# A change to a kernel

A Trainium2 kernel in Tile for eight cores. Each change is traced through the code before it is run; then its result is given, and at the end why.

## The reference

~~~python
import numpy as np
import jax
import jax.numpy as jnp
def _softmax(x, axis=-1):
    return jax.nn.softmax(x, axis=axis)
def _gelu(x):
    return jax.nn.gelu(x, approximate=True)
def _silu(x):
    return jax.nn.silu(x)
def _sigmoid(x):
    return jax.nn.sigmoid(x)
def _layernorm(x, axis=-1, eps=1e-05):
    m = jnp.mean(x, axis=axis, keepdims=True)
    v = jnp.var(x, axis=axis, keepdims=True)
    return (x - m) / jnp.sqrt(v + eps)
def _scatter_add(tgt, idx, src, axis=0):
    return tgt.at[idx].add(src)
def _segment_sum(src, seg, n):
    return jax.ops.segment_sum(src, seg, n)
kernel_name = 'mk_adj_resnorm_d2_adj_r2_3860de'
def setup_float32(seed: int=0):
    np.random.seed(seed)
    _w = jnp.asarray
    def _rec_inputs():
        import jax
        import jax.numpy as jnp
        _gk = jax.random.key(0)
        x = -0.000125 + 0.9999 * jax.random.normal(jax.random.fold_in(_gk, 1), (64, 128, 128), jnp.float32)
        _w = (1.0 + jnp.arange(128, dtype=jnp.float32)) ** (-0.5)
        _w = _w / _w.mean()
        _pij = jnp.clip(0.015625 * _w[:, None] * _w[None, :], 0.0, 1.0)
        _a = jax.random.uniform(jax.random.fold_in(_gk, 2), (128, 128)) < _pij
        _a = jnp.logical_or(_a, jnp.swapaxes(_a, -1, -2))
        _a = jnp.logical_or(_a, jnp.eye(128, dtype=bool))
        _af = _a.astype(jnp.float32)
        _af = _af * jax.random.uniform(jax.random.fold_in(_gk, 3), (128, 128), jnp.float32, 0.05, 0.000488281)
        adj = _af
        return (x, adj)
    x, adj = _rec_inputs()
    def _L0_gnn_setup():
        import jax, jax.numpy as jnp
        import numpy as np
        B, T, D, H = (64, 1024, 128, 128)
        MAX_SKIP = 4
        def _lstm_last(Wih, Whh, bih, bhh, xs):
            N, _, Hd = xs.shape
            bias = bih + bhh
            def step(carry, x_t):
                h, c = carry
                g = x_t @ Wih.T + h @ Whh.T + bias
                i, f, gg, o = jnp.split(g, 4, axis=-1)
                c = jax.nn.sigmoid(f) * c + jax.nn.sigmoid(i) * jnp.tanh(gg)
                h = jax.nn.sigmoid(o) * jnp.tanh(c)
                return ((h, c), None)
            init = (jnp.zeros((N, Hd), xs.dtype), jnp.zeros((N, Hd), xs.dtype))
            (h_last, _), _ = jax.lax.scan(step, init, jnp.swapaxes(xs, 0, 1))
            return h_last
        key = jax.random.key(0)
        ks = jax.random.split(key, 8)
        s = 0.05
        x = jax.random.normal(ks[0], (B, T, D), jnp.float32)
        adj = jax.random.uniform(ks[1], (T, T), jnp.float32) / T
        Wg0 = jax.random.normal(ks[2], (D, H), jnp.float32) * s
        bg0 = jnp.zeros((H,), jnp.float32)
        Wg1 = jax.random.normal(ks[3], (H, H), jnp.float32) * s
        bg1 = jnp.zeros((H,), jnp.float32)
        Wih = jax.random.normal(ks[4], (MAX_SKIP, 4 * H, H), jnp.float32) * s
        Whh = jax.random.normal(ks[5], (MAX_SKIP, 4 * H, H), jnp.float32) * s
        bih = jax.random.normal(ks[6], (MAX_SKIP, 4 * H), jnp.float32) * s
        bhh = jax.random.normal(ks[7], (MAX_SKIP, 4 * H), jnp.float32) * s
        return dict(x=x, adj=adj, Wg0=Wg0, bg0=bg0, Wg1=Wg1, bg1=bg1, Wih=Wih, Whh=Whh, bih=bih, bhh=bhh)
    _L0_gnn_all = _L0_gnn_setup()
    _L0_gnn_in = {k: v for k, v in _L0_gnn_all.items() if k in ('Wg0', 'bg0', 'Wg1', 'bg1', 'Wih', 'Whh', 'bih', 'bhh')}
    del _L0_gnn_all
    def _L1_gnn_setup():
        import jax, jax.numpy as jnp
        import numpy as np
        B, N, IN_DIM, OUT_DIM, H = (2, 2048, 128, 128, 4)
        HEAD_DIM = OUT_DIM // H
        EDGE_P = 0.01
        key = jax.random.key(0)
        k1, k2, k3 = jax.random.split(key, 3)
        h = jax.random.normal(k1, (B, N, IN_DIM), dtype=jnp.float32)
        W = jax.random.normal(k2, (IN_DIM, 3 * OUT_DIM), dtype=jnp.float32) / np.sqrt(IN_DIM)
        adj = (jax.random.uniform(k3, (N, N)) < EDGE_P).astype(jnp.float32)
        adj = jnp.maximum(adj, jnp.eye(N, dtype=jnp.float32))
        return {'h': h, 'W': W, 'adj': adj}
    _L1_gnn_all = _L1_gnn_setup()
    _L1_gnn_in = {k: v for k, v in _L1_gnn_all.items() if k in ('W',)}
    del _L1_gnn_all
    return {'x': x, 'adj': adj, 'L0_gnn_Wg0': _L0_gnn_in['Wg0'], 'L0_gnn_bg0': _L0_gnn_in['bg0'], 'L0_gnn_Wg1': _L0_gnn_in['Wg1'], 'L0_gnn_bg1': _L0_gnn_in['bg1'], 'L0_gnn_Wih': _L0_gnn_in['Wih'], 'L0_gnn_Whh': _L0_gnn_in['Whh'], 'L0_gnn_bih': _L0_gnn_in['bih'], 'L0_gnn_bhh': _L0_gnn_in['bhh'], 'L1_gnn_W': _L1_gnn_in['W']}
def reference_float32(x, adj, L0_gnn_Wg0, L0_gnn_bg0, L0_gnn_Wg1, L0_gnn_bg1, L0_gnn_Wih, L0_gnn_Whh, L0_gnn_bih, L0_gnn_bhh, L1_gnn_W):
    import jax
    import jax.numpy as jnp
    def _L0_gnn_ref(x, adj, Wg0, bg0, Wg1, bg1, Wih, Whh, bih, bhh):
        import jax, jax.numpy as jnp
        import numpy as np
        B, T, D, H = (64, 1024, 128, 128)
        MAX_SKIP = 4
        def _lstm_last(Wih, Whh, bih, bhh, xs):
            N, _, Hd = xs.shape
            bias = bih + bhh
            def step(carry, x_t):
                h, c = carry
                g = x_t @ Wih.T + h @ Whh.T + bias
                i, f, gg, o = jnp.split(g, 4, axis=-1)
                c = jax.nn.sigmoid(f) * c + jax.nn.sigmoid(i) * jnp.tanh(gg)
                h = jax.nn.sigmoid(o) * jnp.tanh(c)
                return ((h, c), None)
            init = (jnp.zeros((N, Hd), xs.dtype), jnp.zeros((N, Hd), xs.dtype))
            (h_last, _), _ = jax.lax.scan(step, init, jnp.swapaxes(xs, 0, 1))
            return h_last
        h = jax.nn.relu(jnp.einsum('ts,bsh->bth', adj, x @ Wg0 + bg0))
        h = jax.nn.relu(jnp.einsum('ts,bsh->bth', adj, h @ Wg1 + bg1))
        Bv, Tv, Hd = h.shape
        for p in range(1, MAX_SKIP + 1):
            nw = Tv // p
            wins = h[:, :nw * p, :].reshape(Bv * nw, p, Hd)
            last = _lstm_last(Wih[p - 1], Whh[p - 1], bih[p - 1], bhh[p - 1], wins)
            idx = jnp.arange(nw) * p + (p - 1)
            h = h.at[:, idx, :].set(last.reshape(Bv, nw, Hd))
        return h
    def _L1_gnn_ref(h, W, adj):
        import jax, jax.numpy as jnp
        import numpy as np
        B, N, IN_DIM, OUT_DIM, H = (2, 2048, 128, 128, 4)
        HEAD_DIM = OUT_DIM // H
        EDGE_P = 0.01
        Bn, Nn, _ = h.shape
        qkv = h @ W
        qkv = qkv.reshape(Bn, Nn, 3, H, HEAD_DIM).transpose(2, 0, 3, 1, 4)
        q, k, v = (qkv[0], qkv[1], qkv[2])
        mask = jnp.where(adj == 0, -jnp.inf, 0.0)
        scores = jnp.einsum('bhid,bhjd->bhij', q, k) / np.sqrt(HEAD_DIM) + mask
        attn = jax.nn.softmax(scores, axis=-1)
        out = jnp.einsum('bhij,bhjd->bhid', attn, v)
        return out.transpose(0, 2, 1, 3).reshape(Bn, Nn, OUT_DIM)
    x = _layernorm(x + _L0_gnn_ref(x, adj, L0_gnn_Wg0, L0_gnn_bg0, L0_gnn_Wg1, L0_gnn_bg1, L0_gnn_Wih, L0_gnn_Whh, L0_gnn_bih, L0_gnn_bhh), axis=-1)
    x = _layernorm(x + _L1_gnn_ref(x, L1_gnn_W, adj), axis=-1)
    return x
_drawn_inputs = setup_float32
def setup_float32(seed=0):
    import zlib
    import numpy as np
    out = dict(_drawn_inputs(seed))
    spreads = {'L0_gnn_bg0': (0.0, 0.8), 'L0_gnn_bg1': (0.0, 0.8)}
    factors = {'L0_gnn_Wg0': 8.0, 'L0_gnn_Wg1': 8.0, 'L0_gnn_Wih': 8.0, 'L0_gnn_Whh': 8.0}
    for name, (base, spread) in spreads.items():
        noise = np.random.default_rng([zlib.crc32(name.encode()), seed]).standard_normal(out[name].shape)
        drawn = base * np.exp(spread * noise) if base else spread * noise
        out[name] = jnp.asarray(drawn.astype(out[name].dtype))
    for name, factor in factors.items():
        out[name] = (out[name] * factor).astype(out[name].dtype)
    return out
def setup_inputs():
    return {k: jnp.asarray(v).astype(jnp.bfloat16) for k, v in setup_float32(0).items()}
def reference(**inputs):
    out = reference_float32(**{k: v.astype(jnp.float32) for k, v in inputs.items()})
    return jax.tree.map(lambda v: v.astype(jnp.bfloat16), out)
~~~

## The kernel

This version passes the check below.

~~~python
import numpy as np
from contextlib import ExitStack
import concourse.bass as bass
import concourse.tile as tile
from concourse import mybir
from concourse.libnrt import PhysicalAddress, get_dma_mask_from_physical, logical_to_physical_core_id
BF = mybir.dt.bfloat16
F32 = mybir.dt.float32
ACT = mybir.ActivationFunctionType
ALU = mybir.AluOpType
AX = mybir.AxisListType
NB = 8
GB = 2
NG = NB // GB
EPS = 1e-5
NEG = -1.0e30
NAT = (1, 0, 3, 2)
def input_shard_spec():
    return {"x": (("core_a", "core_b", "hbm"), None, None)}
def _targets(arm):
    r = arm.logical % 8
    dst_phys = logical_to_physical_core_id(arm.logical - r, arm.node_id_4)
    return r, dst_phys
def kernel(tc, ins, outs):
    nc = tc.nc
    x, adj = ins["x"], ins["adj"]
    Wih, Whh = ins["L0_gnn_Wih"], ins["L0_gnn_Whh"]
    bih, bhh = ins["L0_gnn_bih"], ins["L0_gnn_bhh"]
    W = ins["L1_gnn_W"]
    out = outs[0]
    es = ExitStack()
    with es:
        cst = es.enter_context(tc.tile_pool(name="cst", bufs=1))
        wk = es.enter_context(tc.tile_pool(name="wk", bufs=3))
        psL = es.enter_context(tc.tile_pool(name="psL", bufs=1, space=bass.MemoryType.PSUM))
        psM = es.enter_context(tc.tile_pool(name="psM", bufs=4, space=bass.MemoryType.PSUM))
        def mps(name, dt=F32):
            return psM.tile([128, 512 if dt == F32 else 1024], dt, name=name, tag="misc")
        adj_s = cst.tile([128, 128], BF, name="adj_s")
        nc.sync.dma_start(adj_s[:], adj[:, :])
        xn = [cst.tile([128, GB, 128], BF, name=f"xn{g}") for g in range(NG)]
        for g in range(NG):
            nc.sync.dma_start(xn[g][:], x[g * GB:(g + 1) * GB].rearrange("b t d -> t b d"))
        wg = cst.tile([128, 2, 128], BF, name="wg")
        nc.scalar.dma_start(wg[:, 0, :], ins["L0_gnn_Wg0"][:, :])
        nc.scalar.dma_start(wg[:, 1, :], ins["L0_gnn_Wg1"][:, :])
        bgb = cst.tile([128, 2, 128], BF, name="bgb")
        nc.scalar.dma_start(bgb[:, 0, :], ins["L0_gnn_bg0"][:].partition_broadcast(128))
        nc.scalar.dma_start(bgb[:, 1, :], ins["L0_gnn_bg1"][:].partition_broadcast(128))
        biasT = cst.tile([128, 4, 128], BF, name="biasT")
        nc.vector.memset(biasT[:], 0.0)
        nc.sync.dma_start(biasT[0:4], bih[:, :].rearrange("p (g h) -> g p h", g=4))
        nc.sync.dma_start(biasT[4:8], bhh[:, :].rearrange("p (g h) -> g p h", g=4))
        wihn = [cst.tile([128, 4, 128], BF, name=f"wihn{p}") for p in range(4)]
        whhn = [cst.tile([128, 4, 128], BF, name=f"whhn{p}") for p in range(4)]
        for p in range(4):
            nc.sync.dma_start(wihn[p][:], Wih[p].rearrange("(g r) d -> r g d", g=4))
            if p:
                nc.sync.dma_start(whhn[p][:], Whh[p].rearrange("(g r) d -> r g d", g=4))
        wn = cst.tile([128, 384], BF, name="wn")
        nc.sync.dma_start(wn[:], W[:, :])
        ident = cst.tile([128, 128], BF, name="ident")
        nc.gpsimd.memset(ident[:], 0.0)
        nc.gpsimd.affine_select(out=ident[:], in_=ident[:], compare_op=ALU.not_equal, fill=1.0, base=0,
                                pattern=[[-1, 128]], channel_multiplier=1)
        nident = cst.tile([128, 128], BF, name="nident")
        nc.vector.tensor_scalar(nident[:], ident[:], -1.0, None, op0=ALU.mult)
        sel = cst.tile([128, 4], BF, name="sel")
        for j in range(4):
            nc.vector.tensor_add(sel[:, j:j + 1], ident[:, NAT[j]:NAT[j] + 1], ident[:, NAT[j] + 4:NAT[j] + 5])
        hmask = cst.tile([128, 4], BF, name="hmask")
        nc.vector.tensor_reduce(hmask[:], ident[:].rearrange("p (h e) -> p h e", h=4), axis=AX.X, op=ALU.max)
        mh = cst.tile([128, 2], F32, name="mh")
        nc.vector.memset(mh[:], -0.5)
        mTz = [cst.tile([128, 128], BF, name=f"mTz{g}") for g in range(NG)]
        vaug = [cst.tile([128, GB, 4, 33], BF, name=f"vaug{g}") for g in range(NG)]
        for g in range(NG):
            nc.gpsimd.memset(mTz[g][:], 0.0)
            nc.gpsimd.memset(vaug[g][:, :, :, 32:33], 1.0)
        gath = [cst.tile([128, 8, GB * 128], BF, name=f"gath{g}") for g in range(NG)]
        for g in range(NG):
            nc.gpsimd.memset(gath[g][:], 0.0)
        adjT = cst.tile([128, 128], BF, name="adjT")
        pt = mps("padj", BF)
        nc.tensor.transpose(pt[:, :128], adj_s[:], ident[:])
        nc.vector.tensor_copy(adjT[:], pt[:, :128])
        mb = cst.tile([128, 128], BF, name="mb")
        nc.vector.tensor_scalar(mb[:], adj_s[:], 0.0, NEG, op0=ALU.is_equal, op1=ALU.mult)
        mbT = cst.tile([128, 128], BF, name="mbT")
        nc.vector.tensor_scalar(mbT[:], adjT[:], 0.0, NEG, op0=ALU.is_equal, op1=ALU.mult)
        wT = [cst.tile([128, 8, 128], BF, name=f"wT{p}") for p in range(4)]
        def prep_w(p):
            pw = mps(f"pw{p}", BF)
            nblk = 8 if p else 4
            for j in range(4):
                nc.tensor.transpose(pw[:, j * 128:(j + 1) * 128], wihn[p][:, NAT[j], :], ident[:])
                if p:
                    nc.tensor.transpose(pw[:, (4 + j) * 128:(5 + j) * 128], whhn[p][:, NAT[j], :], ident[:])
            nc.vector.tensor_copy(wT[p][:, :nblk, :], pw[:, :nblk * 128].rearrange("q (a b) -> q a b", b=128))
        hT = [cst.tile([128, GB, 128], BF, name=f"hT{g}") for g in range(NG)]
        GW = GB * 128
        def gcn(g):
            adjB = adjT[:].unsqueeze(1).broadcast_to([128, GB, 128])
            z = mps(f"z{g}")
            for b in range(GB):
                nc.tensor.matmul(z[:, b * 128:(b + 1) * 128], lhsT=xn[g][:, b, :], rhs=adjT[:], start=True, stop=True)
            zT = wk.tile([128, GW], BF, name="zT")
            nc.vector.tensor_copy(zT[:], z[:, :GW])
            h1 = mps(f"h1{g}")
            nc.tensor.matmul(h1[:, :GW], lhsT=wg[:, 0, :], rhs=zT[:], start=True, stop=False)
            nc.tensor.matmul(h1[:, :GW].rearrange("q (b t) -> q b t", b=GB), lhsT=bgb[:, 0, :], rhs=adjB, start=False, stop=True)
            h1T = wk.tile([128, GW], BF, name="h1T")
            nc.scalar.activation(h1T[:], h1[:, :GW], ACT.Relu)
            u2 = mps(f"u2{g}")
            for b in range(GB):
                nc.tensor.matmul(u2[:, b * 128:(b + 1) * 128], lhsT=h1T[:, b * 128:(b + 1) * 128], rhs=wg[:, 1, :], start=True, stop=True)
            u2n = wk.tile([128, GW], BF, name="u2n")
            nc.vector.tensor_copy(u2n[:], u2[:, :GW])
            h2 = mps(f"h2{g}")
            nc.tensor.matmul(h2[:, :GW].rearrange("q (b t) -> q b t", b=GB), lhsT=bgb[:, 1, :], rhs=adjB, start=True, stop=False, skip_group_check=True)
            for b in range(GB):
                nc.tensor.matmul(h2[:, b * 128:(b + 1) * 128], lhsT=u2n[:, b * 128:(b + 1) * 128], rhs=adjT[:], start=False, stop=True, skip_group_check=True)
            nc.scalar.activation(hT[g][:].rearrange("q b t -> q (b t)"), h2[:, :GW], ACT.Relu)
        last_act = [None]
        def lstm_level(g, p):
            nw = 128 // p
            N = GB * nw
            h = hT[g]
            def xs(t):
                return h[:, :, 0:nw * p].rearrange("q b (k p) -> q b k p", p=p)[:, :, :, t]
            def seg(ap):
                return ap.rearrange("q (b k) -> q b k", b=GB)
            hprev = None
            A = wk.tile([128, 5 * N], BF, name=f"A{g}", tag=f"A{g}", bufs=2)
            for t in range(p):
                first, lastt = t == 0, t == p - 1
                lo = 1 if first else 0
                ps = psL.tile([128, 512], F32, name=f"ps{g}_{p}_{t}", tag=f"gate{g}")
                if p == 1:
                    ps2 = mps(f"psg{g}")
                    spans = [(ps, [1, 2]), (ps2, [3])]
                else:
                    spans = [(ps, list(range(lo, 4)))]
                where = {}
                for tl, gates in spans:
                    n = len(gates)
                    nc.tensor.matmul(tl[:, :n * N].rearrange("q (a n) -> q a n", a=n), lhsT=biasT[:, p - 1, :],
                                     rhs=sel[:, gates[0]:gates[0] + n].unsqueeze(2).broadcast_to([128, n, N]),
                                     start=True, stop=False, skip_group_check=True)
                    for k, j in enumerate(gates):
                        dst = tl[:, k * N:(k + 1) * N]
                        where[j] = (tl, k)
                        nc.tensor.matmul(seg(dst), lhsT=wT[p - 1][:, j, :], rhs=xs(t), start=False, stop=first, skip_group_check=True)
                if not first:
                    for j in range(4):
                        tl, k = where[j]
                        nc.tensor.matmul(tl[:, k * N:(k + 1) * N], lhsT=wT[p - 1][:, 4 + j, :], rhs=hprev[:], start=False, stop=True, skip_group_check=True)
                tl, k = where[lo]
                nc.scalar.activation(A[:, lo * N:3 * N], tl[:, k * N:(k + 3 - lo) * N], ACT.Sigmoid)
                tl, k = where[3]
                nc.scalar.activation(A[:, 4 * N:], tl[:, k * N:(k + 1) * N], ACT.Tanh)
                if lastt:
                    ctile = wk.tile([128, N], BF, name=f"C{g}", tag=f"C{g}", bufs=2)
                    C = ctile[:]
                else:
                    An = wk.tile([128, 5 * N], BF, name=f"A{g}", tag=f"A{g}", bufs=2)
                    C = An[:, 3 * N:4 * N]
                if first:
                    nc.vector.tensor_mul(C, A[:, N:2 * N], A[:, 4 * N:])
                else:
                    P = wk.tile([128, 2 * N], BF, name=f"P{g}", tag=f"P{g}", bufs=2)
                    nc.vector.tensor_mul(P[:], A[:, 0:2 * N], A[:, 3 * N:])
                    nc.vector.tensor_add(C, P[:, :N], P[:, N:])
                T = wk.tile([128, N], BF, name=f"T{g}", tag=f"T{g}", bufs=2)
                last_act[0] = nc.scalar.activation(T[:], C, ACT.Tanh)
                if lastt:
                    nc.vector.tensor_mul(xs(p - 1), seg(A[:, 2 * N:3 * N]), seg(T[:]))
                else:
                    hprev = wk.tile([128, N], BF, name=f"H{g}", tag=f"H{g}", bufs=2)
                    nc.vector.tensor_mul(hprev[:], A[:, 2 * N:3 * N], T[:])
                    A = An
        def stats(src, g, nm):
            st = wk.tile([128, GB, 6], F32, name=f"st{nm}")
            mv = wk.tile([128, GB, 2], F32, name=f"mv{nm}")
            for b in range(GB):
                nc.vector.bn_stats(st[:, b, :], src(b))
                nc.vector.bn_aggr(mv[:, b, :], st[:, b, :])
            ve = wk.tile([128, GB], F32, name=f"ve{nm}")
            rs = wk.tile([128, GB], F32, name=f"rs{nm}")
            nc.gpsimd.tensor_scalar(ve[:], mv[:, :, 1], EPS, None, op0=ALU.add)
            nc.gpsimd.tensor_tensor(rs[:], ve[:], mh[:, :GB], op=ALU.pow)
            return mv, rs
        wqT = cst.tile([128, 2, 128], BF, name="wqT")
        wqz = cst.tile([128, 4, 128], BF, name="wqz")
        Mh = cst.tile([128, 4, 128], BF, name="Mh")
        def prep_qk():
            pq = mps("pq", BF)
            nc.tensor.transpose(pq[:, 0:128], wn[:, 0:128], ident[:])
            nc.tensor.transpose(pq[:, 128:256], wn[:, 128:256], ident[:])
            nc.vector.tensor_copy(wqT[:].rearrange("q a b -> q (a b)"), pq[:, :256])
            nc.vector.tensor_mul(wqz[:], wqT[:, 0, :].unsqueeze(1).broadcast_to([128, 4, 128]),
                                 hmask[:].unsqueeze(2).broadcast_to([128, 4, 128]))
            pm = mps("pm")
            for h in range(4):
                nc.tensor.matmul(pm[:, h * 128:(h + 1) * 128], lhsT=wqz[:, h, :], rhs=wqT[:, 1, :], start=True, stop=True)
            nc.vector.tensor_copy(Mh[:].rearrange("q a b -> q (a b)"), pm[:])
        x1 = [cst.tile([128, GB, 128], BF, name=f"x1{g}") for g in range(NG)]
        x1T = [cst.tile([128, GB, 128], BF, name=f"x1T{g}") for g in range(NG)]
        Gt = [cst.tile([128, 4, GB, 128], BF, name=f"Gt{g}") for g in range(NG)]
        def pre_attn(g):
            xh = mps(f"xh{g}")
            xv = xh[:, :GW].rearrange("q (b d) -> q b d", b=GB)
            nc.tensor.matmul(xv, lhsT=ident[:], rhs=xn[g][:], start=True, stop=False, skip_group_check=True)
            for b in range(GB):
                nc.tensor.matmul(xv[:, b, :], lhsT=hT[g][:, b, :], rhs=ident[:], start=False, stop=True, skip_group_check=True)
            mv, rs = stats(lambda b: xv[:, b, :], g, "a")
            for b in range(GB):
                nc.vector.tensor_scalar(x1[g][:, b, :], xv[:, b, :], mv[:, b, 0:1], rs[:, b:b + 1], op0=ALU.subtract, op1=ALU.mult)
            pt = mps(f"pt{g}", BF)
            for b in range(GB):
                nc.tensor.transpose(pt[:, b * 128:(b + 1) * 128], x1[g][:, b, :], ident[:])
            nc.vector.tensor_copy(x1T[g][:].rearrange("q a b -> q (a b)"), pt[:, :GW])
            for hh in range(2):
                gp = mps(f"gp{g}{hh}")
                for k in range(2):
                    nc.tensor.matmul(gp[:, k * GW:(k + 1) * GW], lhsT=Mh[:, hh * 2 + k, :], rhs=x1T[g][:].rearrange("q a b -> q (a b)"), start=True, stop=True)
                nc.vector.tensor_copy(Gt[g][:, hh * 2:hh * 2 + 2].rearrange("q a b c -> q (a b c)"), gp[:])
            vp = mps(f"vp{g}")
            for b in range(GB):
                nc.tensor.matmul(vp[:, b * 128:(b + 1) * 128], lhsT=x1T[g][:, b, :], rhs=wn[:, 256:384], start=True, stop=True)
            nc.scalar.copy(vaug[g][:, :, :, 0:32], vp[:, :GW].rearrange("q (b h e) -> q b h e", b=GB, h=4))
            m8 = wk.tile([128, GB * 4], BF, name="m8")
            for b in range(GB):
                sp = mps(f"sp{g}{b}")
                nc.tensor.matmul(sp[:].rearrange("q (h j) -> q h j", h=4), lhsT=ident[:], rhs=mb[:].unsqueeze(1).broadcast_to([128, 4, 128]),
                                 start=True, stop=False, skip_group_check=True)
                for h in range(4):
                    nc.tensor.matmul(sp[:, h * 128:(h + 1) * 128], lhsT=Gt[g][:, h, b, :], rhs=x1T[g][:, b, :], start=False, stop=True, skip_group_check=True)
                nc.vector.tensor_reduce(m8[:, b * 4:(b + 1) * 4], sp[:].rearrange("q (h j) -> q h j", h=4), axis=AX.X, op=ALU.max)
            pmt = mps(f"pmt{g}", BF)
            nc.tensor.transpose(pmt[:GB * 4, :128], m8[:], ident[:])
            nc.vector.tensor_copy(mTz[g][:GB * 4, :], pmt[:GB * 4, :128])
        scale = 1.0 / float(np.sqrt(32.0))
        ot = [cst.tile([128, GB, 128], BF, name=f"ot{g}") for g in range(NG)]
        def attn(g):
            pT = []
            for b in range(GB):
                st = mps(f"st{g}{b}")
                sv = st[:].rearrange("q (h i) -> q h i", h=4)
                nc.tensor.matmul(sv, lhsT=ident[:], rhs=mbT[:].unsqueeze(1).broadcast_to([128, 4, 128]), start=True, stop=False, skip_group_check=True)
                nc.tensor.matmul(sv, lhsT=x1T[g][:, b, :], rhs=Gt[g][:, :, b, :], start=False, stop=False, skip_group_check=True)
                for h in range(4):
                    k = b * 4 + h
                    nc.tensor.matmul(sv[:, h, :], lhsT=nident[:, k:k + 1].broadcast_to([128, 128]), rhs=mTz[g][:], start=False, stop=True, skip_group_check=True)
                pTt = wk.tile([128, 4, 128], BF, name="pT", bufs=4)
                e = nc.scalar.activation(pTt[:], sv, ACT.Exp, scale=scale)
                tc.add_manual_dep(e.ins, last_act[0].ins.name, mybir.DependencyInfo(mybir.DependencyClass.NoSync, mybir.DependencyReason.DATA), reason="table")
                pT.append(pTt)
            op = mps(f"op{g}")
            ov = op[:, :GB * 132].rearrange("q (b h e) -> q b h e", b=GB, h=4)
            for b in range(GB):
                for h in range(4):
                    nc.tensor.matmul(ov[:, b, h, :], lhsT=pT[b][:, h, :], rhs=vaug[g][:, b, h, :], start=True, stop=True, skip_group_check=True)
            rc = wk.tile([128, GB, 4], F32, name="rc")
            nc.vector.reciprocal(rc[:], ov[:, :, :, 32])
            y = wk.tile([128, GB, 128], BF, name="y")
            nc.vector.tensor_mul(y[:].rearrange("q b (h e) -> q b h e", h=4), ov[:, :, :, 0:32], rc[:].unsqueeze(3).broadcast_to([128, GB, 4, 32]))
            y2 = wk.tile([128, GB, 128], BF, name="y2")
            nc.vector.tensor_add(y2[:], y[:], x1[g][:])
            mv, rs = stats(lambda b: y2[:, b, :], g, "b")
            for b in range(GB):
                nc.vector.tensor_scalar(ot[g][:, b, :], y2[:, b, :], mv[:, b, 0:1], rs[:, b:b + 1], op0=ALU.subtract, op1=ALU.mult)
        prep_w(0)
        for g in range(NG):
            gcn(g)
            if g == 0:
                for p in range(1, 4):
                    prep_w(p)
                prep_qk()
        for g in range(NG):
            for p in range(1, 5):
                lstm_level(g, p)
        for g in range(NG):
            pre_attn(g)
        with tc.collective(replica_groups=[list(range(8))], shared_outs=[t[:] for t in gath], sems=NG) as cc:
            for g in range(NG):
                attn(g)
                orow = out[:, :, :].rearrange("(r b) t d -> t r b d", r=8)
                nc.sync.dma_start(orow[:, 0, g * GB:(g + 1) * GB, :], ot[g][:])
                for arm in tc.SwitchCoreId([mybir.EngineType.Pool]):
                    r, dst = _targets(arm)
                    pa = PhysicalAddress.from_phys(dst, node_id=arm.node_id_4)
                    mask = get_dma_mask_from_physical(arm.pa.phys, dst)
                    if r == 0:
                        if g == 0:
                            cc.wait_entry_barrier(synchronizes=[gath[0][:]])
                        inc = 0
                        for k in range(1, 8):
                            src = logical_to_physical_core_id(arm.logical + k, arm.node_id_4)
                            inc += bin(get_dma_mask_from_physical(src, dst)).count("1")
                        cc.wait_inc(cc.sems[g], inc, acquire=[gath[g][:]])
                    else:
                        cc.remote_dma(gath[g][:, r, :], ot[g][:].rearrange("q b d -> q (b d)"), remote_sem=cc.sems[g],
                                      pid=pa.pnc, routing_id=pa.rid, dma_engine_mask=mask)
                gv = gath[g][:, 1:8, :].rearrange("q r (b d) -> q r b d", b=GB)
                for b in range(GB):
                    nc.sync.dma_start(orow[:, 1:8, g * GB + b, :], gv[:, :, b, :])
~~~

## The check

Each version is built for the chip and then run in the instruction-level simulator with its race detector on. The run must end, and the outputs must be finite and agree with the reference within bounds. A version can fail by a data race, a semaphore race, a deadlock, NaN or inf, wrong values, a read of memory that it has not written, or a refusal by the build. The simulator fills memory that was never written with NaN and refuses most reads of bytes that still belong to an earlier tile. Tile gives a tile its slot at its first write; tiles of one tag take their slots in the order in which the code first writes them, while other ready work may be reordered; a deadlock over slots is found when the kernel is built.

## Change 1, to the kernel above

~~~diff
--- before.py
+++ after.py
@@ -14,6 +14,7 @@
 NG = NB // GB
 EPS = 1e-5
 NEG = -1.0e30
+STAG = 1.5
 NAT = (1, 0, 3, 2)
 def input_shard_spec():
     return {"x": (("core_a", "core_b", "hbm"), None, None)}
@@ -36,28 +37,33 @@
         psM = es.enter_context(tc.tile_pool(name="psM", bufs=4, space=bass.MemoryType.PSUM))
         def mps(name, dt=F32):
             return psM.tile([128, 512 if dt == F32 else 1024], dt, name=name, tag="misc")
+        nc.scalar.preload_act_table(ACT.Sigmoid)
         adj_s = cst.tile([128, 128], BF, name="adj_s")
+        xn = [cst.tile([128, GB, 128], BF, name=f"xn{g}") for g in range(NG)]
+        wg = cst.tile([128, 2, 128], BF, name="wg")
+        bgb = cst.tile([128, 2, 128], BF, name="bgb")
+        biasT = cst.tile([128, 4, 128], BF, name="biasT")
+        wihn = [cst.tile([128, 4, 128], BF, name=f"wihn{p}") for p in range(4)]
+        whhn = [cst.tile([128, 4, 128], BF, name=f"whhn{p}") if p else None for p in range(4)]
+        wn = cst.tile([128, 384], BF, name="wn")
+        def ld_x(g, eng):
+            eng.dma_start(xn[g][:], x[g * GB:(g + 1) * GB].rearrange("b t d -> t b d"))
+        nc.vector.memset(biasT[:], 0.0)
         nc.sync.dma_start(adj_s[:], adj[:, :])
-        xn = [cst.tile([128, GB, 128], BF, name=f"xn{g}") for g in range(NG)]
-        for g in range(NG):
-            nc.sync.dma_start(xn[g][:], x[g * GB:(g + 1) * GB].rearrange("b t d -> t b d"))
-        wg = cst.tile([128, 2, 128], BF, name="wg")
         nc.scalar.dma_start(wg[:, 0, :], ins["L0_gnn_Wg0"][:, :])
+        ld_x(0, nc.sync)
+        nc.scalar.dma_start(bgb[:, 0, :], ins["L0_gnn_bg0"][:].partition_broadcast(128))
+        nc.sync.dma_start(wihn[0][:], Wih[0].rearrange("(g r) d -> r g d", g=4))
         nc.scalar.dma_start(wg[:, 1, :], ins["L0_gnn_Wg1"][:, :])
-        bgb = cst.tile([128, 2, 128], BF, name="bgb")
-        nc.scalar.dma_start(bgb[:, 0, :], ins["L0_gnn_bg0"][:].partition_broadcast(128))
+        ld_x(1, nc.sync)
         nc.scalar.dma_start(bgb[:, 1, :], ins["L0_gnn_bg1"][:].partition_broadcast(128))
-        biasT = cst.tile([128, 4, 128], BF, name="biasT")
-        nc.vector.memset(biasT[:], 0.0)
-        nc.sync.dma_start(biasT[0:4], bih[:, :].rearrange("p (g h) -> g p h", g=4))
-        nc.sync.dma_start(biasT[4:8], bhh[:, :].rearrange("p (g h) -> g p h", g=4))
-        wihn = [cst.tile([128, 4, 128], BF, name=f"wihn{p}") for p in range(4)]
-        whhn = [cst.tile([128, 4, 128], BF, name=f"whhn{p}") for p in range(4)]
-        for p in range(4):
+        ld_x(2, nc.sync)
+        nc.scalar.dma_start(biasT[0:4], bih[:, :].rearrange("p (g h) -> g p h", g=4))
+        ld_x(3, nc.sync)
+        nc.scalar.dma_start(biasT[4:8], bhh[:, :].rearrange("p (g h) -> g p h", g=4))
+        for p in range(1, 4):
             nc.sync.dma_start(wihn[p][:], Wih[p].rearrange("(g r) d -> r g d", g=4))
-            if p:
-                nc.sync.dma_start(whhn[p][:], Whh[p].rearrange("(g r) d -> r g d", g=4))
-        wn = cst.tile([128, 384], BF, name="wn")
+            nc.sync.dma_start(whhn[p][:], Whh[p].rearrange("(g r) d -> r g d", g=4))
         nc.sync.dma_start(wn[:], W[:, :])
         ident = cst.tile([128, 128], BF, name="ident")
         nc.gpsimd.memset(ident[:], 0.0)
@@ -77,9 +83,7 @@
         for g in range(NG):
             nc.gpsimd.memset(mTz[g][:], 0.0)
             nc.gpsimd.memset(vaug[g][:, :, :, 32:33], 1.0)
-        gath = [cst.tile([128, 8, GB * 128], BF, name=f"gath{g}") for g in range(NG)]
-        for g in range(NG):
-            nc.gpsimd.memset(gath[g][:], 0.0)
+        gath = [nc.dram_tensor(f"gath{g}", [7, GB, 128, 128], BF) for g in range(NG)]
         adjT = cst.tile([128, 128], BF, name="adjT")
         pt = mps("padj", BF)
         nc.tensor.transpose(pt[:, :128], adj_s[:], ident[:])
@@ -179,6 +183,7 @@
                     hprev = wk.tile([128, N], BF, name=f"H{g}", tag=f"H{g}", bufs=2)
                     nc.vector.tensor_mul(hprev[:], A[:, 2 * N:3 * N], T[:])
                     A = An
+                yield
         def stats(src, g, nm):
             st = wk.tile([128, GB, 6], F32, name=f"st{nm}")
             mv = wk.tile([128, GB, 2], F32, name=f"mv{nm}")
@@ -266,10 +271,11 @@
             y = wk.tile([128, GB, 128], BF, name="y")
             nc.vector.tensor_mul(y[:].rearrange("q b (h e) -> q b h e", h=4), ov[:, :, :, 0:32], rc[:].unsqueeze(3).broadcast_to([128, GB, 4, 32]))
             y2 = wk.tile([128, GB, 128], BF, name="y2")
-            nc.vector.tensor_add(y2[:], y[:], x1[g][:])
+            eng = nc.gpsimd if g < NG - 1 else nc.vector
+            eng.tensor_add(y2[:], y[:], x1[g][:])
             mv, rs = stats(lambda b: y2[:, b, :], g, "b")
             for b in range(GB):
-                nc.vector.tensor_scalar(ot[g][:, b, :], y2[:, b, :], mv[:, b, 0:1], rs[:, b:b + 1], op0=ALU.subtract, op1=ALU.mult)
+                eng.tensor_scalar(ot[g][:, b, :], y2[:, b, :], mv[:, b, 0:1], rs[:, b:b + 1], op0=ALU.subtract, op1=ALU.mult)
         prep_w(0)
         for g in range(NG):
             gcn(g)
@@ -277,12 +283,15 @@
                 for p in range(1, 4):
                     prep_w(p)
                 prep_qk()
-        for g in range(NG):
+        def lstm(g):
             for p in range(1, 5):
-                lstm_level(g, p)
+                yield from lstm_level(g, p)
+        gens = [lstm(g) for g in range(NG)]
+        for _, g in sorted((k + STAG * g, g) for g in range(NG) for k in range(10)):
+            next(gens[g])
         for g in range(NG):
             pre_attn(g)
-        with tc.collective(replica_groups=[list(range(8))], shared_outs=[t[:] for t in gath], sems=NG) as cc:
+        with tc.collective(replica_groups=[list(range(8))], shared_outs=[t[:, :, :, :] for t in gath], sems=NG) as cc:
             for g in range(NG):
                 attn(g)
                 orow = out[:, :, :].rearrange("(r b) t d -> t r b d", r=8)
@@ -293,15 +302,13 @@
                     mask = get_dma_mask_from_physical(arm.pa.phys, dst)
                     if r == 0:
                         if g == 0:
-                            cc.wait_entry_barrier(synchronizes=[gath[0][:]])
+                            cc.wait_entry_barrier(synchronizes=[gath[0][:, :, :, :]])
                         inc = 0
                         for k in range(1, 8):
                             src = logical_to_physical_core_id(arm.logical + k, arm.node_id_4)
                             inc += bin(get_dma_mask_from_physical(src, dst)).count("1")
-                        cc.wait_inc(cc.sems[g], inc, acquire=[gath[g][:]])
+                        cc.wait_inc(cc.sems[g], inc, acquire=[gath[g][:, :, :, :]])
                     else:
-                        cc.remote_dma(gath[g][:, r, :], ot[g][:].rearrange("q b d -> q (b d)"), remote_sem=cc.sems[g],
+                        cc.remote_dma(gath[g][r - 1].rearrange("b t d -> t b d"), ot[g][:], remote_sem=cc.sems[g],
                                       pid=pa.pnc, routing_id=pa.rid, dma_engine_mask=mask)
-                gv = gath[g][:, 1:8, :].rearrange("q r (b d) -> q r b d", b=GB)
-                for b in range(GB):
-                    nc.sync.dma_start(orow[:, 1:8, g * GB + b, :], gv[:, :, b, :])
+                nc.sync.dma_start(out[:, :, :].rearrange("(r b) t d -> r b t d", r=8)[1:8, g * GB:(g + 1) * GB], gath[g][:, :, :, :])
~~~

### Trace

1. Hunks in order.
- `STAG = 1.5` is added.
- `preload_act_table(ACT.Sigmoid)` is added on ScalarE.
- The loads are reordered over the sync and scalar queues. `whhn[0]` becomes `None`, and `biasT` loads move to scalar.
- `gath` changes from four zeroed SBUF tiles `[128, 8, 256]` to four DRAM tensors `[7, 2, 128, 128]`; the memsets go.
- `lstm_level` gains a `yield` per time step, touching tags `gate{g}`, `A{g}`, `C{g}`, `P{g}`, `T{g}`, `H{g}` and `misc`.
- `y2` and the final normalisation move to Pool for g = 0, 1, 2.
- The LSTM driver interleaves four generators.
- `shared_outs`, the barrier, `wait_inc` and `remote_dma` name the DRAM tensors. The remote slot becomes `r - 1`.
- The last store is one DRAM-to-DRAM DMA per g.

2. Loads. `whhn[0]` is read only under `if p:` in `prep_w`, and `nblk = 4` for p = 0, so `None` is never indexed. Every other tile is still fully loaded: `adj_s`, `wihn[0]` alone, `wihn[1..3]` and `whhn[1..3]` in the loop, `xn` by `ld_x(0..3)`, both halves of `wg` and `bgb`, then `wn`. `biasT` is memset on VectorE before the two DMAs overwrite partitions 0:4 and 4:8. These are the same tile, so Tile orders the write after the write even across queues. HWDGE issue from ACT is legal and nothing is cast.

3. Table preload. Which functions follow? Relu, Sigmoid and Tanh, then a ScalarE copy, then Exp. The Trainium skill's ScalarE activation page puts tanh in `sigmoid_and_others` and relu in every set, and says the back end places a load before each activation that needs one. The preload therefore cannot leave a wrong table for Exp. The builder method's own body is not printed.

4. Generator trips. One generator yields p times at level p: 1 + 2 + 3 + 4 = 10. The driver calls `next` for k = 0..9, exactly ten times each. The tenth call stops at the yield after p = 4, t = 3, and the `xs(p - 1)` write precedes that yield. Nothing is left unexecuted, and no `StopIteration` is met.

5. Order from `sorted`. Keys are k + 1.5g: (0,0), (1,0), (1.5,1), (2,0), (2.5,1), (3,0), (3,2) ... and finally (13.5,3). Ties at equal keys resolve by g. Within one g, k ascends, so `hT[g]` levels keep their order. `last_act[0]` ends at group 3's last Tanh, the last LSTM activation in code order. All Exps come later in the code, so the NoSync edge from each Exp points backward and no cycle forms.

6. PSUM slots under interleaving. psL has four tags with one buffer each, and psM has four buffers: 4 + 4 = 8 banks, unchanged. Could `gate{0}` be held while group 1 waits? Each group has its own tag, and its bank is released by its own two activations. `psg{g}` takes a misc slot at k = 0 of each group. First writes come at keys 0, 1.5, 3 and 4.5, and each is freed by one Tanh that depends on no later misc tile. No slot cycle arises.

7. SBUF rings under interleaving. Tag `A{g}` has two slots. In a middle trip, p = 3, t = 1: A holds slot a, and `An` takes slot b at the `C` write. `hprev` is the last read of slot a. The next `An` is first written at t = 2 only if t is not last, by which time A's readers are earlier in program order. Groups share none of these tags, so interleaving cannot make one wait on another's slot.

8. Pool arithmetic. `y`, `x1[g]`, `y2`, `mv`, `rs` and `ot[g]` are all SBUF tiles, so Pool's lack of a PSUM port is not hit; PSUM reads `ov` stay on VectorE. `rs` is written by Pool and then read by Pool. The Trainium skill's GPSIMD page warns about reading partitions that a different core wrote; here each partition reads its own value, and Tile tracks the tile besides. Pointer scalars are F32 for both operands, as before.

9. Does the Pool wait deadlock core 0? Pool there may block on `cc.wait_inc(cc.sems[0], ...)` before `y2` of g = 1. The increments come from cores 1..7, whose arms run only `cc.remote_dma`. A sender's transfer does not need core 0's later attention groups, so the chain ends. `y` has three buffers; g = 1 and 2 may wait for Pool, but Pool resumes once peers arrive.

10. Semaphore count. `inc` sums the masks of k = 1..7, and each peer sends once per g with the same mask function. `cc.sems[g]` is separate per g. Both new APs lead with a dimension of 128 (`t` on DRAM, partitions on `ot`), so the destination's slowest dimension remains 128 as before. No increment of one g can satisfy another's wait.

11. Remote destination. `gath[g][r - 1]` for r = 1..7 gives slots 0..6 of 7, each `[2, 128, 128]`, rearranged to `[128, 2, 128]`, which matches `ot[g]`. Slots are disjoint. The Trainium skill's hangs page counts a remote DMA into HBM among remote writes, so an HBM destination exists in hardware. How the builder resolves a raw DRAM tensor in `shared_outs` is not printed.

12. Final store. `out` viewed as `[8, 8, 128, 128]` and sliced `[1:8, 2g:2g+2]` is `[7, 2, 128, 128]`, equal to `gath[g]`. Row r = 1 reads slot 0, written by core 1: the offset matches. Local results go to r = 0, which is disjoint. Core 0's read follows `acquire=[gath[g][:, :, :, :]]`, which names exactly the bytes read, so the sync DMA has a dependency on the wait.

13. Who writes `gath` on cores 1..7? The old code memset it there; the new code does not. The final `nc.sync.dma_start` sits outside the `SwitchCoreId` arms, so those cores also copy their own `gath[g]`, which nobody fills, into rows 1..7 of their own `out`. In the simulator those bytes would be NaN. Is that data used? It goes by DMA straight to `out` rows of cores 1..7, and no compute reads it. The old code left zeros in those rows and passed, so those cores' rows cannot be what is compared; core 0's is. Whether a plain DRAM copy of unwritten bytes is itself refused, or those cores' outputs are tested for finiteness, is not shown. This remains the open hazard.

14. Races from the removed memset. Formerly a remote write had to follow the local zeroing through the entry barrier. Now no local write to `gath` precedes it on core 0, so one write-after-write hazard disappears. The barrier naming only `gath[0]` leaves nothing in `gath[1..3]` to order.

15. Weighing. The schedule changes, slots, counts, shapes and index shift hold. The riskiest new access is the copy of `gath[g]`: on core 0 it is closed by `cc.wait_inc(..., acquire=[gath[g][:, :, :, :]])`; on cores 1..7 it carries unwritten bytes to rows outside the comparison. If that is caught, the failure is a read of memory never written, or NaN in an output. The forecast is a pass, with that reservation.

Verdict before the run: it passes the check (chance of passing: 62 in 100).

### Result

The version produced NaN or inf.

~~~text
concourse.bass_interp.WorkerFailure: Worker process crashed during simulation: 8 (exit code 1)
Worker 8 raised bass_rust.NonfiniteError: gath0 has 229376 nan elements, 100%
~~~

## Trying a fix

Step 13 found it: `gath0` has 7·2·128·128 = 229376 elements, all NaN on worker 8, likely a sending core, where nothing fills it. A repair must write `gath` on every core before the entry barrier; skipping the copy there would leave `out` rows unwritten.

~~~diff
--- before.py
+++ after.py
@@ -85,4 +85,8 @@
             nc.gpsimd.memset(vaug[g][:, :, :, 32:33], 1.0)
         gath = [nc.dram_tensor(f"gath{g}", [7, GB, 128, 128], BF) for g in range(NG)]
+        zg = cst.tile([128, 7 * GB, 128], BF, name="zg")
+        nc.gpsimd.memset(zg[:], 0.0)
+        for g in range(NG):
+            nc.sync.dma_start(gath[g][:, :, :, :].rearrange("r b t d -> t (r b) d"), zg[:])
         adjT = cst.tile([128, 128], BF, name="adjT")
         pt = mps("padj", BF)
@@ -303,5 +307,5 @@
                     if r == 0:
                         if g == 0:
-                            cc.wait_entry_barrier(synchronizes=[gath[0][:, :, :, :]])
+                            cc.wait_entry_barrier(synchronizes=[t[:, :, :, :] for t in gath])
                         inc = 0
                         for k in range(1, 8):
~~~

Each core now copies zeros or received data, never unwritten bytes, and `zg` takes 3584 bytes per partition where `gath` held 16384. The new risk is the zeroing DMA on the receiver: a remote write must come after it. If raw DRAM tensors are not followed like tiles, a race or wrong values will show. A pass is somewhat more likely than not. Chance of passing: 66 in 100.

The patched version passed the check.

The pass confirms that filling `gath` cures the fault; the patched version was not run on a chip. "A repair must write `gath` on every core" is false: core 0 needs no local fill. Moving the store under `if r == 0:` after `cc.wait_inc`, with an SP arm, would also remove the read. Core 0's seven slots all arrive remotely, so its zeroing only adds writes and order. The patch gives back the removed zeroing. The wider `synchronizes` list was not tested alone.

## Why change 1 failed

The rule comes from the check as printed: memory never written holds NaN, and a version fails by NaN. A store after the `SwitchCoreId` arms is executed by all eight cores. It may wait there for a padded count, but no wait supplies data. The passing kernel has the same unguarded store, protected by `nc.gpsimd.memset(gath[g][:], 0.0)`: cores 1 to 7 copied zeros.

On a chip only the checker objects: cores 1 to 7 would copy stale DRAM bytes into rows 1 to 7 of their own `out`, which the first kernel left as zeros and still passed; not run there.

The trace in hindsight. Step 13 found the access, then called the refusal "not shown", and step 15 forecast a pass because the rows lie "outside the comparison". That assumed only compared values matter, while the printed check fails NaN and also a read of memory that the version has not written. Which of the two would be reported first was the only doubt left. Step 13's inference that those rows are not compared is sound; resting the forecast on it was the error.

Step 14 is right that the removed memset takes a hazard away. The patched version brings that order back, now between a DMA and the remote writes.

Step 9 is wrong in its premise: `cc.wait_inc` as called executes nothing and holds no engine, so Pool never blocks there. Its conclusion stands. Step 12's dependency on core 0 holds: a reader after the join waits for the largest announced count. Step 6 is loose: at p = 1 the Sigmoid alone reads the `gate{g}` bank, because the Tanh reads `ps2`; its conclusion holds.

To carry over. When a receive buffer loses its initial fill, check every core that executes the read, including the senders: a read placed after the core switch runs on cores whose copy of the buffer nobody writes, and the simulator rejects its NaN even if the result is never compared.
